# A change to a kernel

A Trainium2 kernel in raw Bass. Each change is traced through the code before it is run; then its result is given, and at the end why.

## The inputs

The reference program's inputs, by name, type and shape:

~~~text
L0_attn_x: float32 [8, 512, 256]
L0_attn_wq: float32 [256, 256]
L0_attn_wk: float32 [256, 256]
L0_attn_wv: float32 [256, 256]
L0_attn_wo: float32 [256, 256]
L0_ffn_router_w: float32 [64, 256]
L0_ffn_w_gate: float32 [64, 256, 192]
L0_ffn_w_up: float32 [64, 256, 192]
L0_ffn_w_down: float32 [64, 192, 256]
L0_ffn_ws_gate_up: float32 [256, 384]
L0_ffn_ws_down: float32 [192, 256]
L1_attn_Wq: float32 [512, 256]
L1_attn_Wkv_down: float32 [64, 256]
L1_attn_Wk_up: float32 [512, 64]
L1_attn_Wv_up: float32 [512, 64]
L1_attn_Wo: float32 [256, 512]
L1_ffn_Wq: float32 [256, 512]
L1_ffn_Wk: float32 [256, 512]
L1_ffn_Ws: float32 [256, 40]
L1_ffn_Wd: float32 [256, 40]
L1_ffn_Wv: float32 [5, 256, 64]
L1_ffn_Wo: float32 [5, 64, 256]
~~~

## The kernel

This version passes the check below. Parts that the changes do not touch are left out, as marked.

~~~python
from contextlib import ExitStack
import numpy as np
import concourse.bass as bass
from concourse import mybir
F32 = mybir.dt.float32
F32R = mybir.dt.float32r
BF16 = mybir.dt.bfloat16
I32 = mybir.dt.int32
U32 = mybir.dt.uint32
ALU = mybir.AluOpType
ACT = mybir.ActivationFunctionType
AX = mybir.AxisListType.X
P = 128
B, N, D = 8, 512, 256
T = B * N
NT = N // P
DC = D // P
EPS = 1e-5
H0, DH0 = 16, 16
GH = 4
NG = H0 // GH
QV = DH0 + 2
SL = 64
RING = 2 * GH
CLAMP = 1e-6
SURE = 1e-3
E, K, F, CAP = 64, 8, 192, 128
FC = F - P
ROW = D + E
SLOTS = E * CAP
LOW = -3.0e38
H1, DH1, R1 = 8, 64, 64
C1 = H1 * DH1 // P
SE, SEL = 5, 2
SV = SE * DH1
class Tally:
    def __init__(self, sem):
        self.sem, self.n, self.turn, self.per, self.first = sem, 0, None, 0, 0
    def add(self, n=1, back=0):
        self.n += n
        v = self.n - back
        return v if self.turn is None else self.turn * self.per + v
    def enter(self, turn, per):
        self.turn, self.per, self.first = turn, per, self.n
    def leave(self, turns):
        assert self.n - self.first == self.per, (str(self.sem), self.n - self.first, self.per)
        self.turn, self.n = None, self.first + turns * self.per
class View:
    def __init__(self, sems, per, turns):
        self.sems, self.per, self.turns = sems, per, turns
        self.t, self.turn, self.value = {}, None, None
    def tally(self, name):
        if name not in self.t:
            self.t[name] = Tally(self.sems[name.split("/")[0]])
            if self.turn is not None:
                self.t[name].enter(self.turn, self.per[name.split("/")[0]])
        return self.t[name]
    def next(self, name, n=1):
        return self.tally(name).add(n)
    def due(self, name, lag, n=1):
        self.value = self.tally(name).add(n, back=lag)
        return not (isinstance(self.value, int) and self.value <= 0)
    def all_due(self, name):
        return self.due(name, 0, 0)
    def enter(self, turn):
        self.turn = turn
        for name, t in self.t.items():
            t.enter(turn, self.per[name.split("/")[0]])
    def leave(self):
        self.turn = None
        for t in self.t.values():
# ... lines 72 to 84 stand in the diff
TO_DVE = [
# ... lines 86 to 93 stand in the diff
    (4, "late", "place_group", 0, "this"), (4, "late", "norm2", 0, "before"),
    (5, "late", "split", 2, "after"), (5, "late", "logits", 0, "before"), (5, "late", "gate_up", 0, "before"),
    (5, "late", "gate_up", 1, "before"), (5, "late", "split", 3, "after"),
    (6, "early", "gate_up", 2, "before"), (6, "early", "gate_up", 3, "before"), (6, "late", "take_group", 1, "this"),
    (6, "late", "split", 4, "after"), (6, "late", "split", 5, "after"), (6, "late", "place_group", 1, "this"),
    (7, "early", "slots", 0, "before"), (7, "late", "split", 6, "after"), (7, "late", "split", 7, "after"),
    (7, "late", "weights", 0, "before"),
]
D_PRODUCTS = ("shared", "place_group", "values", "output", "clamp_sign", "clamp_apply", "logits", "gate_up", "slots")
D_COUNT = sum(t[2] in D_PRODUCTS for t in TO_DVE) + H0
A_COUNT = len(TO_ACT)
REFILLS = 2 * PAIRS
SCATTERS = NT * K // PAIRS
PER_BATCH = dict(
    x_in=16, res_in=16, var=1, rstd=1, xn=1, signs=1, clamps=1, work_d=D_COUNT, took_d=D_COUNT, work_a=A_COUNT - REFILLS,
    refill_in=REFILLS, took_a=A_COUNT, split=PAIRS, scores=2 * H0, scores_free=2 * H0, root=H0, w=H0,
    p=H0, pv=H0, o_sb=NG, ao=1, x1=1, var2=1, rstd2=1, xn2=1, mask=1, shifted=1, exps=1,
    weights=1, slots=1, scattered=16 * NT * K, gu=1, silu=1, hid=1, acc=1,
    xn2_out=16, weights_out=16, acc_out=16,
)
def stage_one(nc, sems, sb, ps, dram, cst, TIDF):
    x_b, xn_b, pw_b, acc_b, table = dram
    ident, strict, ones16, onesf, selq, mhalf = (cst[k] for k in ("ident", "strict", "ones16", "onesf", "selq", "mhalf"))
    wqkv, wo, wrt, wgu, wdn = (cst[k] for k in ("wqkv", "wo", "wrt", "wgu", "wdn"))
    eoff, dum, koff = cst["eoff"], cst["dum"], cst["koff"]
    XL = sb("XL", [P, NT, D])
    XT = sb("XT", [P, DC, N])
    QK = sb("QK", [P, 2, PAIRS, NT, 2, QV])
    SQ = sb("SQ", [P, 2, N])
    ST = sb("ST", [P, 2, 2, 2 * NT, SL])
    QT = sb("QT", [P, PAIRS, N], F32R)
    KT = sb("KT", [P, PAIRS, N], F32R)
    V = [sb(f"VAL{i}", [P, NT, H0, DH0 + 1]) for i in range(2)]
    TT = sb("TT", [P, RING, NT, N])
    SS = sb("SS", [P, GH, NT, N])
    OS = sb("OS", [P, N])
    AO = sb("AO", [P, NT, D])
    X1 = sb("X1", [P, NT, D])
    GU = sb("GU", [P, NT, 2 * F])
    LG = sb("LG", [P, NT, E])
    MM = sb("MM", [P, NT, E])
    MK = sb("MK", [P, NT, E])
    MKB = sb("MKB", [P, NT, E], BF16)
    LS = sb("LS", [P, NT, E])
    PW = sb("PW", [P, NT, E])
    V2 = sb("V2", [P, NT, E])
    CNT = sb("CNT", [P, E])
    M8 = sb("M8", [P, NT, K])
    K8 = sb("K8", [P, NT, K])
    KO = sb("KO", [P, NT * K])
    IDX = sb("IDX", [P, NT * K], U32)
    TID = sb("TID", [P, NT], U32)
    NR = sb("NR", [P, 2, PAIRS, NT, 2])
    AM = [sb(f"AM{i}", [P, 2, PAIRS, NT, 2]) for i in range(2)]
    RR = sb("RR", [P, 2, PAIRS, NT, 2])
    MX = sb("MX", [P, 2])
    MS = sb("MS", [2, 2])
    SLOW = sb("SLOW", [P, 2])
    SLOWI = [sb(f"SLOWI{i}", [P, 1], I32) for i in range(2)]
    RI = sb("RI", [P, NT, GH])
    stat = [sb(f"stat{i}", [P, NT, 6]) for i in range(2)]
    mv = [sb(f"mv{i}", [P, NT, 2]) for i in range(2)]
    var = [sb(f"var{i}", [P, NT]) for i in range(2)]
    rstd = [sb(f"rstd{i}", [P, NT]) for i in range(2)]
    sm = sb("sm", [P, NT, 2])
    SC = [ps(f"SC{i}", [P, 2, N]) for i in range(2)]
    OB = ps("OB", [P, N])
    WKD = [ps(f"WKD{i}", [P, N]) for i in range(2)]
    WKA = ps("WKA", [P, N])
    def flags(b):
        return dict(this=0 <= b < B, before=1 <= b <= B, after=-1 <= b < B - 1, before2=2 <= b <= B + 1)
    def pipeline(cycle, first=None, last=None):
        v = View(sems, {}, 1)
        v.items = 0
        if first:
            first(v)
        for b in range(-1, B + 2):
            for p in range(PAIRS):
                cycle(v, b, b % 2, p, **flags(b))
        if last:
            last(v)
    def a_slot(v, parts, par, p, slot, **of):
        for at, s, name, i, whose in TO_ACT:
            if at == p and s == slot and of[whose]:
                parts[name](v, i, par)
    def d_tasks(v, parts, par, p, when, **of):
        for at, w, name, i, whose in TO_DVE:
            if at == p and w in when and name in parts and of[whose]:
                parts[name](v, i, par)
# ... lines 183 to 186 left out
    with block as block:
        @block.sync
        def _(sp):
            def first(v):
                sp.dma_start(XL[:], x_b[0]).then_inc(sems["x_in"], 16)
            def cycle(v, b, par, p, this, before, after, before2):
                if p == 1 and before2:
# ... lines 194 to 202 left out
                    sp.dma_start(xn_b[b - 1], XL[:]).then_inc(sems["xn2_out"], 16)
                    v.tally("xn2_out").add(16)
                if p == 6:
                    if before:
                        if v.all_due("xn2_out"):
                            sp.wait_ge(sems["xn2_out"], v.value)
                        sp.wait_ge(sems["mask"], v.next("mask"))
                    elif after:
                        sp.wait_ge(sems["signs"], b + 2)
                    if after and (not isinstance(b, int) or b + 2 < B):
                        sp.dma_start(XL[:], x_b[b + 2]).then_inc(sems["x_in"], 16)
                if p == 7 and before:
                    sp.wait_ge(sems["weights"], v.next("weights"))
                    sp.dma_start(pw_b[b - 1], PW[:]).then_inc(sems["weights_out"], 16)
            def last(v):
                for name in ("acc_out", "xn2_out", "weights_out"):
                    sp.wait_ge(sems[name], 16 * B)
            pipeline(cycle, first, last)
        @block.tensor
        def _(pe):
            def item_d(v):
                if v.due("took_d", 2):
                    pe.wait_ge(sems["took_d"], v.value)
                return bank_d(v)
            def item_a(v):
                if v.due("took_a", 1):
                    pe.wait_ge(sems["took_a"], v.value)
                return WKA
            def turned_in(v):
                if v.all_due("took_a"):
                    pe.wait_ge(sems["took_a"], v.value)
            def transposes(v, src, c0, n=P):
                bank = item_a(v)
                for j in range(NT):
                    ins = pe.transpose(bank[0:n, j * P:(j + 1) * P], src[:, j, c0:c0 + n], ident[:])
                ins.then_inc(sems["work_a"], 1)
            def product(bank, j, w, n, c0=0):
                for c in range(DC):
                    ins = pe.matmul(bank[:, c0:c0 + n], XT[:, c, j * P:(j + 1) * P], w[:, c, :],
                                    start=(c == 0), stop=(c == DC - 1))
                return ins
            def turn(v, c, par):
                if c == 0:
                    pe.wait_ge(sems["xn"], v.next("xn"))
                transposes(v, XL, c * P)
            def project(v, j, par):
                turned_in(v)
                product(item_a(v), j, wqkv[:, :, 0:2 * D], 2 * D).then_inc(sems["work_a"], 1)
            def values(v, i, par):
                turned_in(v)
                bank = item_d(v)
                product(bank, 2 * i, wqkv[:, :, 2 * D:3 * D], D)
                product(bank, 2 * i + 1, wqkv[:, :, 2 * D:3 * D], D, D).then_inc(sems["work_d"], 1)
            def clamp_sign(v, i, par):
                pe.wait_ge(sems["signs"], v.next("signs"))
                pe.transpose(item_d(v)[0:2, 0:P], MX[:], ident[:]).then_inc(sems["work_d"], 1)
            def clamp_apply(v, i, par):
                pe.wait_ge(sems["clamps"], v.next("clamps"))
                pe.matmul(item_d(v)[:, 0:2], onesf[0:2, :], MS[:], start=True, stop=True).then_inc(sems["work_d"], 1)
            def refill(v, i, par):
                pair, side = i // 2, i % 2
                if side == 0:
                    pe.wait_ge(sems["split"], v.next("split"))
                bank = item_a(v)
                for j in range(NT):
                    ins = pe.transpose(bank[:, j * P:(j + 1) * P],
                                       ST[:, pair % 2, side, 2 * j:2 * j + 2, :].rearrange("p a b -> p (a b)"), ident[:])
                ins.then_inc(sems["refill_in"], 1)
            def scores(v, pair, r):
                h2, half = r // 2, r % 2
                lo, hi = SL * h2, SL * h2 + 3 * QV
                if v.due("scores_free", 2):
                    pe.wait_ge(sems["scores_free"], v.value)
                for m in range(2):
                    mt = 2 * half + m
                    ins = pe.matmul(SC[half][:, m, :], KT[lo:hi, pair, mt * P:(mt + 1) * P], QT[lo:hi, pair, :],
                                    start=True, stop=True)
                ins.then_inc(sems["scores"], 1)
            def query_norms(v, pair):
                for h2 in range(2):
# ... lines 283 to 298 stand in the diff
                bank = item_d(v)
                for j in range(NT):
                    ins = pe.transpose(bank[:, j * P:(j + 1) * P], OS[:, j * P:(j + 1) * P], ident[:])
                ins.then_inc(sems["work_d"], 1)
            def turn_ao(v, c, par):
                if c == 0:
                    pe.wait_ge(sems["ao"], v.next("ao"))
                transposes(v, AO, c * P)
            def output(v, i, par):
                turned_in(v)
                bank = item_d(v)
                product(bank, 2 * i, wo, D)
                product(bank, 2 * i + 1, wo, D, D).then_inc(sems["work_d"], 1)
            def turn2(v, c, par):
                if c == 0:
                    pe.wait_ge(sems["xn2"], v.next("xn2"))
                transposes(v, XL, c * P)
            def logits(v, i, par):
                turned_in(v)
                bank = item_d(v)
                for j in range(NT):
                    ins = product(bank, j, wrt, E, j * E)
                ins.then_inc(sems["work_d"], 1)
            def gate_up(v, j, par):
                product(item_d(v), j, wgu, 2 * F).then_inc(sems["work_d"], 1)
            def slots(v, i, par):
                pe.wait_ge(sems["mask"], v.next("mask"))
                bank = item_d(v)
                for j in range(NT + 1):
                    for i in range(min(j + 1, NT)):
                        ins = pe.matmul(bank[:, j * E:(j + 1) * E], strict[:] if i == j else ones16[:],
                                        MKB[:, i, :], start=(i == 0), stop=(i == min(j, NT - 1)))
                ins.then_inc(sems["work_d"], 1)
            def turn_hid(v, c, par):
                if c == 0:
                    pe.wait_ge(sems["hid"], v.next("hid"))
                transposes(v, GU, c * (F - P))
            def shared(v, i, par):
                turned_in(v)
                bank = item_d(v)
                for j in (2 * i, 2 * i + 1):
                    out = bank[:, D * (j % 2):D * (j % 2) + D]
                    pe.matmul(out, XT[:, 0, j * P:(j + 1) * P], wdn[:, 0, :], start=True, stop=False)
                    ins = pe.matmul(out, XT[P - FC:P, 1, j * P:(j + 1) * P], wdn[P - FC:P, 1, :], start=False, stop=True)
                ins.then_inc(sems["work_d"], 1)
            a_parts = dict(turn=turn, project=project, refill=refill, turn_ao=turn_ao, turn2=turn2, turn_hid=turn_hid)
            d_parts = dict(values=values, clamp_sign=clamp_sign, clamp_apply=clamp_apply, place_group=place_group,
                           output=output, logits=logits, gate_up=gate_up, slots=slots, shared=shared)
# ... lines 347 to 364 stand in the diff
                if follows:
                    scores(v, ahead, 1)
                a_slot(v, a_parts, par, p, 4, **of)
                d_tasks(v, d_parts, par, p, ("late",), **of)
                a_slot(v, a_parts, par, p, 5, **of)
                a_slot(v, a_parts, par, p, 6, **of)
                if follows:
                    query_norms(v, ahead)
            pipeline(cycle)
        @block.vector
        def _(dve):
            slow = [None, None]
            def stats_of(v, x, i, name):
                for j in range(NT):
                    dve.bn_stats(stat[i][:, j, :], x[:, j, :])
                dve.drain()
                for j in range(NT):
                    dve.bn_aggr(mv[i][:, j, :], stat[i][:, j, :])
                dve.drain()
                dve.tensor_scalar(var[i][:], mv[i][:, :, 1], EPS, None, ALU.add).then_inc(sems[name], 1)
            def normalise(v, out, x, i, name, ready):
                dve.wait_ge(sems[name], v.next(name))
                for j in range(NT):
                    ins = dve.tensor_scalar(out[:, j, :], x[:, j, :], mv[i][:, j, 0:1], rstd[i][:, j:j + 1],
                                            ALU.subtract, ALU.mult)
                ins.then_inc(sems[ready], 1)
            def stats(v, i, par):
                dve.wait_ge(sems["x_in"], v.next("x_in", 16))
                stats_of(v, XL, 0, "var")
            def norm(v, i, par):
                normalise(v, XL, XL, 0, "rstd", "xn")
            def values(v, i, par):
                dve.wait_ge(sems["work_d"], v.next("work_d"))
                bank = bank_d(v)
                dve.tensor_copy(V[1 - par][:, 2 * i:2 * i + 2, :, 0:DH0].rearrange("p j h d -> p (j h) d"),
                                bank[:].rearrange("p (g d) -> p g d", d=DH0)).then_inc(sems["took_d"], 1)
            def norms(v, i, par):
                for side in range(2):
                    qk = QK[:, side].rearrange("p q j h d -> p (q j h) d")[:, :, 0:DH0]
                    sq = SQ[:].rearrange("p a (g d) -> p (a g) d", d=DH0)
                    dve.tensor_tensor(sq, qk, qk, ALU.mult)
                    dve.drain()
                    dve.tensor_reduce(NR[:, side].rearrange("p q j h -> p (q j h)"), sq, AX, ALU.add)
                    dve.drain()
                am = AM[1 - par]
                dve.tensor_scalar(am[:], NR[:], -1.0, 1.0, ALU.mult, ALU.add)
                dve.drain()
                flat = am[:].rearrange("p s q j h -> p (s q j h)")
                dve.tensor_reduce(MX[:, 0:1], flat, AX, ALU.max)
                dve.tensor_reduce(MX[:, 1:2], flat, AX, ALU.min)
                dve.drain()
                dve.tensor_scalar(MX[:, 1:2], MX[:, 1:2], -1.0, None, ALU.mult).then_inc(sems["signs"], 1)
            def clamp_sign(v, i, par):
                dve.wait_ge(sems["work_d"], v.next("work_d"))
                bank = bank_d(v)
                dve.tensor_reduce(MS[:, 0:1], bank[0:2, 0:P], AX, ALU.max).then_inc(sems["took_d"], 1)
                dve.drain()
                dve.tensor_scalar(MS[:, 1:2], MS[:, 0:1], -SURE, None, ALU.is_gt)
                dve.drain()
                dve.tensor_copy(MS[:, 0:1], MS[:, 1:2]).then_inc(sems["clamps"], 1)
            def clamp_apply(v, i, par):
                am = AM[1 - par][:].rearrange("p s q j h -> p s (q j h)")
                nr, rr = (t[:].rearrange("p s q j h -> p s (q j h)") for t in (NR, RR))
                qk = QK[:].rearrange("p s q j h d -> p s (q j h) d")
                dve.wait_ge(sems["work_d"], v.next("work_d"))
                bank = bank_d(v)
                dve.tensor_scalar(SLOW[:], bank[:, 0:2], 1.5, None, ALU.is_gt).then_inc(sems["took_d"], 1)
                dve.drain()
                dve.tensor_scalar(SLOW[:, 1:2], SLOW[:, 0:1], -1.0, 1.0, ALU.mult, ALU.add)
                dve.tensor_copy(SLOWI[1 - par][:], SLOW[:, 0:1])
                dve.drain()
                dve.tensor_scalar(rr, am, SLOW[:, 1:2], SLOW[:, 0:1], ALU.mult, ALU.add)
                dve.drain()
                dve.reciprocal(rr, rr)
                dve.drain()
                dve.tensor_scalar(rr[:, 1], rr[:, 1], -4.0, None, ALU.mult)
                dve.drain()
                dve.tensor_tensor(qk[:, 0, :, DH0], nr[:, 0], rr[:, 0], ALU.mult)
                dve.tensor_copy(qk[:, 0, :, DH0 + 1], rr[:, 0])
                dve.tensor_scalar(qk[:, 1, :, DH0], rr[:, 1], -0.5, None, ALU.mult)
                dve.scalar_tensor_tensor(qk[:, 1, :, DH0 + 1], nr[:, 1], -0.5, rr[:, 1], ALU.mult, ALU.mult)
                flat = QK[:].rearrange("p s q j h d -> p (s q j h) d")[:, :, 0:DH0]
                dve.tensor_tensor(flat, flat, RR[:].rearrange("p s q j h -> p (s q j h)").unsqueeze(2)
                                  .to_broadcast([P, NT * 2 * H0, DH0]), ALU.mult)
                dve.drain()
            def split(v, pair, par):
                if v.due("refill_in", 4, 2):
                    dve.wait_ge(sems["refill_in"], v.value)
                q, k = (QK[:, side, pair].rearrange("p j h d -> p (j h) d") for side in range(2))
                q_st, k_st = (ST[:, pair % 2, side] for side in range(2))
# ... lines 455 to 461 left out
            def room(v, h2):
                if h2 == 0 and v.due("pv", RING, 2):
                    dve.wait_ge(sems["pv"], v.value)
                if h2 == 0 and v.due("w", GH, 2):
                    dve.wait_ge(sems["w"], v.value)
            def distances_slow(v, par, pair):
                dve.wait_ge(sems["work_d"], v.next("work_d", 2))
                for h2 in range(2):
                    dve.tensor_scalar(SQ[:, h2, :], bank_d(v)[:], -1.0, 1.0, ALU.mult, ALU.add).then_inc(sems["took_d"], 1)
                dve.drain()
                for h2 in range(2):
                    h = 2 * pair + h2
                    tt, ss = TT[:, h % RING], SS[:, h % GH]
                    room(v, h2)
                    for half in range(2):
                        dve.wait_ge(sems["scores"], v.next("scores"))
                        for m in range(2):
                            mt = 2 * half + m
                            dve.tensor_scalar(ss[:, mt, :], SQ[:, h2, :], AM[par][:, 1, pair, mt, h2:h2 + 1], CLAMP,
                                              ALU.mult, ALU.max)
                            dve.drain()
                            dve.reciprocal(ss[:, mt, :], ss[:, mt, :])
                            dve.drain()
                            dve.scalar_tensor_tensor(tt[:, mt, :], SC[half][:, m, :], 0.0, ss[:, mt, :], ALU.max, ALU.mult)
                            dve.drain()
                            ins = dve.scalar_tensor_tensor(ss[:, mt, :], tt[:, mt, :], 2.0, tt[:, mt, :], ALU.add, ALU.mult)
                            dve.drain()
                        ins.then_inc(sems["scores_free"], 1)
            def distances(v, par, pair):
                for h2 in range(2):
                    h = 2 * pair + h2
                    tt, ss = TT[:, h % RING], SS[:, h % GH]
# ... lines 494 to 502 left out
                        dve.wait_ge(sems["work_d"], v.next("work_d", 2))
                        dve.sem_inc(sems["took_d"], 2)
            def scores(v, par, pair):
                if pair == 0:
                    slow[par] = dve.value_load(SLOWI[par][0:1, 0:1])
                kept, items = {k: t.n for k, t in v.t.items()}, v.items
                with dve.If(slow[par] > 0):
                    distances_slow(v, par, pair)
# ... lines 511 to 513 left out
                with dve.Else():
                    distances(v, par, pair)
                v.items = items + 2
                dve.drain()
            def take_group(v, g, par):
                dve.wait_ge(sems["pv"], v.next("pv/groups", GH))
                dve.tensor_copy(OS[:], OB[:]).then_inc(sems["o_sb"], 1)
            def place_group(v, g, par):
                dve.wait_ge(sems["work_d"], v.next("work_d"))
                bank = bank_d(v)
                view = bank[:].rearrange("p (j r d) -> p j r d", j=NT, r=GH)
                dve.reciprocal(RI[:], view[:, :, :, DH0])
                dve.drain()
                out = AO[:].rearrange("p j (h d) -> p j h d", d=DH0)[:, :, GH * g:GH * g + GH, :]
                for j in range(NT):
                    ins = dve.tensor_tensor(out[:, j], view[:, j, :, 0:DH0],
                                            RI[:, j, :].unsqueeze(2).to_broadcast([P, GH, DH0]), ALU.mult)
                ins.then_inc(sems["took_d"], 1)
# ... lines 532 to 537 left out
                dve.wait_ge(sems["work_d"], v.next("work_d"))
                x1 = X1[:, 2 * i:2 * i + 2, :].rearrange("p j d -> p (j d)")
                dve.tensor_tensor(x1, x1, bank_d(v)[:], ALU.add).then_inc(sems["took_d"], 1)
# ... lines 541 to 543 left out
            def norm2(v, i, par):
                if v.due("xn2_out", 16, 16):
# ... lines 546 to 548 left out
                dve.wait_ge(sems["work_d"], v.next("work_d"))
                bank = bank_d(v)
                dve.tensor_copy(LG[:], bank[:, 0:NT * E].rearrange("p (j e) -> p j e", e=E)).then_inc(sems["took_d"], 1)
# ... lines 552 to 563 left out
                dve.wait_ge(sems["work_d"], v.next("work_d"))
                dve.tensor_copy(GU[:, j, :], bank_d(v)[:, 0:2 * F]).then_inc(sems["took_d"], 1)
# ... lines 566 to 568 left out
            def slots(v, i, par):
                dve.wait_ge(sems["work_d"], v.next("work_d"))
# ... lines 571 to 576 left out
                   .then_inc(sems["took_d"], 1)
# ... lines 578 to 597 left out
                if v.due("scattered", 16 * NT * K, 16 * NT * K):
# ... lines 599 to 604 left out
            def weights(v, i, par):
                dve.wait_ge(sems["exps"], v.next("exps"))
                if v.due("weights_out", 16, 16):
# ... lines 608 to 619 left out
                dve.wait_ge(sems["work_d"], v.next("work_d"))
                x1 = X1[:, 2 * i:2 * i + 2, :].rearrange("p j d -> p (j d)")
                dve.tensor_tensor(x1, x1, bank_d(v)[:], ALU.add).then_inc(sems["took_d"], 1)
# ... lines 623 to 625 left out
            parts = dict(stats=stats, norm=norm, values=values, norms=norms, clamp_sign=clamp_sign, clamp_apply=clamp_apply,
                         split=split, take_group=take_group, place_group=place_group, output=output, stats2=stats2,
                         norm2=norm2, logits=logits, gate_up=gate_up, slots=slots, weights=weights, shared=shared)
            def first(v):
                dve.memset(CNT[:], 0.0)
                dve.memset(ST[:], 0.0)
                dve.memset(OB[:], 0.0)
                for i in range(2):
                    dve.memset(V[i][:], 1.0)
                dve.drain()
            def cycle(v, b, par, p, **of):
                if of["this"]:
                    scores(v, par, p)
                d_tasks(v, parts, par, p, ("early", "late"), **of)
            pipeline(cycle, first)
        @block.scalar
        def _(act):
            def root(v, h):
                act.wait_ge(sems["scores_free"], v.next("scores_free", 2))
                act.activation(SS[:, h % GH], SS[:, h % GH], ACT.Sqrt).then_inc(sems["root"], 1)
            def logarithm(v, h):
                act.wait_ge(sems["w"], v.next("w"))
                act.activation(TT[:, h % RING], TT[:, h % RING], ACT.Ln, bias=1.0)
            def numerator(v, h):
                act.drain()
                act.activation(TT[:, h % RING], TT[:, h % RING], ACT.Exp, scale=-1.0).then_inc(sems["p"], 1)
# ... lines 652 to 654 left out
            def project(v, j, par):
                act.wait_ge(sems["work_a"], v.next("work_a"))
                act.activation(QK[:, :, :, j, :, 0:DH0].rearrange("p s q h d -> p (s q) h d"),
                               WKA[:].rearrange("p (g h d) -> p g h d", h=2, d=DH0), ACT.Copy).then_inc(sems["took_a"], 1)
            def refill(v, i, par):
                act.wait_ge(sems["refill_in"], v.next("refill_in"))
                act.activation((QT, KT)[i % 2][:, i // 2, :], WKA[:], ACT.Copy).then_inc(sems["took_a"], 1)
            parts = dict(turn=to_xt, turn_ao=to_xt, turn2=to_xt, turn_hid=to_xt, project=project, refill=refill)
            def cycle(v, b, par, p, **of):
                roots = of["this"] if p else of["before"]
                numerators = of["this"] if p > 1 else of["before"]
                h_root, h_num = 2 * ((p - 1) % PAIRS), 2 * ((p - 2) % PAIRS)
                a_slot(v, parts, par, p, 0, **of)
                if roots:
                    root(v, h_root)
                a_slot(v, parts, par, p, 1, **of)
                if roots:
                    root(v, h_root + 1)
                a_slot(v, parts, par, p, 2, **of)
                if p == 7 and of["before"]:
# ... lines 675 to 679 left out
                a_slot(v, parts, par, p, 3, **of)
                if numerators:
                    numerator(v, h_num)
                a_slot(v, parts, par, p, 4, **of)
                if numerators:
                    logarithm(v, h_num + 1)
                a_slot(v, parts, par, p, 5, **of)
                if numerators:
                    numerator(v, h_num + 1)
                if p == 6 and of["before"]:
                    act.wait_ge(sems["shifted"], v.next("shifted"))
                    act.activation(LS[:], LS[:], ACT.Exp).then_inc(sems["exps"], 1)
                a_slot(v, parts, par, p, 6, **of)
            pipeline(cycle)
        @block.gpsimd
        def _(pool):
# ... lines 696 to 698 left out
            def add_root(v, h):
                pool.wait_ge(sems["root"], v.next("root"))
                tt = TT[:, h % RING].rearrange("p a b -> p (a b)")
                ss = SS[:, h % GH].rearrange("p a b -> p (a b)")
# ... lines 703 to 707 left out
            def cycle(v, b, par, p, this, before, after, before2):
                if this if p else before:
                    for h2 in range(2):
                        add_root(v, 2 * ((p - 1) % PAIRS) + h2)
# ... lines 712 to 715 left out
                if p < PAIRS - 1 and before2:
                    scatter(v, SCATTERS * (p + 1))
                if p == PAIRS - 1 and before:
# ... lines 719 to 728 left out
def stage_two(nc, sems, sb, ps, dram, ident):
# ... lines 730 to 751 left out
    def experts(eng, first, step, last):
# ... lines 753 to 756 left out
        with eng.Fori(0, TURNS) as turn:
            v.enter(turn)
            for u in range(UN):
                step(v, UN * turn + UN + u, u, True, True)
# ... lines 761 to 764 left out
    with nc.Block() as block:
        @block.sync
        def _(sp):
            def step(v, e, u, before, after):
                if v.due("y", UN):
# ... lines 770 to 776 left out
        def _(pool):
# ... lines 778 to 782 left out
            def add(v, u):
                if v.due("added", 16, 16):
# ... lines 785 to 803 left out
        def _(pe):
# ... lines 805 to 820 left out
            def down(v, u):
                pe.wait_ge(sems["he"], v.next("he"))
                if v.due("ys", 2):
# ... lines 824 to 840 left out
        def _(act):
            def step(v, e, u, before, after):
                act.wait_ge(sems["gu_e"], v.next("gu_e"))
                if v.due("h_e", 2):
# ... lines 845 to 847 left out
                if v.due("y", 2):
# ... lines 849 to 853 left out
        def _(dve):
# ... lines 855 to 860 left out
            def weigh(v, e, u):
                dve.wait_ge(sems["y"], v.next("y"))
                if v.due("added", 32, 16):
# ... lines 864 to 875 left out
            def step(v, e, u, before, after):
# ... lines 877 to 882 left out
                if v.due("h_tr", 2):
# ... lines 884 to 911 left out
def stage_three(nc, sems, sb, ps, dram, w, ident):
# ... lines 913 to 949 left out
    S = [ps(f"S{i}", [P, N]) for i in range(2)]
# ... lines 951 to 961 left out
    def passes(eng, parts, unit=None, begin=None, end=None, ends_turn=None):
# ... lines 963 to 985 left out
        with eng.Fori(0, TURNS) as turn:
            v.enter(turn)
            run(1, 2, 2, (turn + 1, OUT_1), (turn + 1, PREP_2), (turn, OUT_2),
                (turn + 1, STREAM))
            run(2, 1, 1, (turn + 3, PREP_1))
# ... lines 991 to 1000 left out
    with nc.Block() as block:
# ... lines 1002 to 1043 left out
        def _(pe):
            def item(v, reader):
                name = "free_" + reader.lower()
                if v.due(name, 1):
# ... lines 1048 to 1137 left out
            def turn(v, u):
# ... lines 1139 to 1142 left out
            def attend(v, kind, u):
                h, j = u // NT, u % NT
                if j == 0:
                    if v.due("head", 2):
                        pe.wait_ge(sems["head"], v.value)
                    if kind == 2:
                        pe.wait_ge(sems["vh"], v.next("vh"))
                pe.wait_ge(sems["in_" + "da"[u % 2]], v.next("in_" + "da"[u % 2]))
                for m in range(NT):
                    ins = pe.matmul(OP[h % 2][:, j, 0:DH1], PT[u % 2][:, m, :], VN[kind][:, m, h * DH1:(h + 1) * DH1],
                                    start=(m == 0), stop=(m == NT - 1))
                ins.then_inc(sems["pv_" + "da"[u % 2]], 1)
# ... lines 1155 to 1157 left out
            def unit(v, kind, u, before, after):
                turn(v, u)
# ... lines 1160 to 1163 left out
                if u > 0:
                    attend(v, kind, u - 1)
                elif before:
                    attend(v, before, UNITS - 1)
            def end(v, kind):
                attend(v, kind, UNITS - 1)
# ... lines 1170 to 1181 left out
        def _(act):
# ... lines 1183 to 1193 left out
            def numerators(v, u):
                h, j = u // NT, u % NT
                if j == 0:
                    if v.due("head", 2):
                        act.wait_ge(sems["head"], v.value)
                act.wait_ge(sems["peak"], v.next("peak"))
                if u % 2 == 0:
                    if v.due("turned_d", 1):
# ... lines 1202 to 1206 left out
            def unit(v, kind, u, before, after):
# ... lines 1208 to 1211 left out
                if u % 2:
                    act.wait_ge(sems["turned_a"], v.next("turned_a"))
                    if v.due("pv_a", 1):
# ... lines 1215 to 1224 left out
        def _(dve):
# ... lines 1226 to 1236 left out
            def stats(v, second, b):
# ... lines 1238 to 1240 left out
                if v.due("normed", 1):
# ... lines 1242 to 1277 left out
            def choose(v, i, b):
# ... lines 1279 to 1294 left out
                if i == 3:
                    count = CN[:].rearrange("p (j s h) e -> p j s h e", j=NT, s=2)
                    if v.due("vh", H1, H1):
# ... lines 1298 to 1309 left out
            def close(v, kind, h):
# ... lines 1311 to 1313 left out
                if kind == 2:
                    if v.due("gadd", 2):
# ... lines 1316 to 1321 left out
            def unit(v, kind, u, before, after):
# ... lines 1323 to 1326 left out
                if u % 2 == 0:
                    dve.wait_ge(sems["turned_d"], v.next("turned_d"))
                    if v.due("pv_d", 1):
# ... lines 1330 to 1408 left out
        sems = {n: top.enter_context(nc.semaphore(n)) for n in names}
# ... lines 1410 to 1445 left out
def setup(nc, sems, sb, cst, tidf, weights, dram):
# ... lines 1447 to 1450 left out
    with ExitStack() as own:
# ... lines 1452 to 1455 left out
        with nc.Block() as block:
# ... lines 1457 to 1475 left out
            def _(pool):
# ... lines 1477 to 1488 left out
                for r in (DH0, DH0 + 2 * QV, SL + DH0, SL + DH0 + 2 * QV):
# ... lines 1490 to 1508 left out
def kernel(**inputs):
# ... lines 1510 to 1532 left out
    build(nc, *args.values(), l1w, out)
    r = _run(nc, [arrays], core_ids=[0])
    return r.results[0]["out"]
~~~

## The check

Each version is built for the chip and then run in the instruction-level simulator with its race detector on. The run must end, and the outputs must be finite and agree with the reference within bounds. A version can fail by a data race, a semaphore race, a deadlock, NaN or inf, wrong values, a read of memory that it has not written, or a refusal by the build. The simulator fills memory that was never written with NaN and refuses most reads of bytes that still belong to an earlier tile. The race detector takes semaphore waits and drains, with what follows from them, as order. Queue order serves between TensorE's matmuls and transposes, except in the row-tile case below; on another engine it does not order a compute instruction's write after an earlier compute instruction's read, whatever the distance. It also counts as data races, when nothing orders them, two engines on one PSUM bank and 32-partition quadrant, reads included; two matmuls from different row tiles of one tiling mode into one bank and quadrant; and two Pool instructions in which different Q7 cores both read or both write the same 16 partitions, the cores being counted from each operand's start partition. A wait on an engine's compute instruction covers its earlier compute instructions. Most reads of SBUF or PSUM bytes last written under another tensor's name are refused, padding included.

## Change 1, to the kernel above

~~~diff
--- before.py
+++ after.py
@@ -72,13 +72,13 @@
             t.leave(self.turns)
 PAIRS = H0 // 2
 TO_ACT = [
-    (0, 3, "turn_hid", 0, "before2"), (0, 4, "turn_hid", 1, "before2"),
-    (0, 5, "refill", 12, "this"), (0, 6, "refill", 13, "this"), (1, 0, "refill", 14, "this"), (1, 1, "refill", 15, "this"),
-    (1, 3, "turn", 0, "after"), (1, 4, "turn", 1, "after"),
-    (1, 5, "project", 0, "after"), (1, 6, "project", 1, "after"), (2, 0, "project", 2, "after"), (2, 1, "project", 3, "after"),
-    (3, 3, "turn_ao", 0, "before"), (3, 4, "turn_ao", 1, "before"),
-    (5, 0, "refill", 0, "after"), (5, 1, "refill", 1, "after"), (5, 2, "refill", 2, "after"),
-    (5, 3, "turn2", 0, "before"), (5, 4, "turn2", 1, "before"), (5, 5, "refill", 3, "after"),
+    (0, 1, "turn_hid", 0, "before2"), (0, 2, "turn_hid", 1, "before2"),
+    (0, 4, "refill", 12, "this"), (0, 5, "refill", 13, "this"), (0, 6, "refill", 14, "this"), (1, 0, "refill", 15, "this"),
+    (1, 1, "turn", 0, "after"), (1, 2, "turn", 1, "after"),
+    (1, 4, "project", 0, "after"), (1, 5, "project", 1, "after"), (1, 6, "project", 2, "after"), (2, 0, "project", 3, "after"),
+    (3, 1, "turn_ao", 0, "before"), (3, 2, "turn_ao", 1, "before"),
+    (5, 0, "refill", 0, "after"), (5, 1, "turn2", 0, "before"), (5, 2, "turn2", 1, "before"),
+    (5, 3, "refill", 1, "after"), (5, 4, "refill", 2, "after"), (5, 5, "refill", 3, "after"),
     (6, 0, "refill", 4, "after"), (6, 1, "refill", 5, "after"), (6, 3, "refill", 6, "after"), (6, 4, "refill", 7, "after"),
     (7, 0, "refill", 8, "after"), (7, 1, "refill", 9, "after"), (7, 3, "refill", 10, "after"), (7, 4, "refill", 11, "after"),
 ]
@@ -86,8 +86,8 @@
     (0, "late", "stats", 0, "after"), (0, "late", "take_group", 2, "before"), (0, "late", "place_group", 2, "before"),
     (0, "late", "norm", 0, "after"),
     (1, "early", "shared", 0, "before2"), (1, "early", "shared", 1, "before2"),
-    (2, "early", "values", 0, "after"), (2, "early", "values", 1, "after"), (2, "late", "take_group", 3, "before"),
-    (2, "late", "norms", 0, "after"), (2, "late", "place_group", 3, "before"), (2, "late", "clamp_sign", 0, "after"),
+    (2, "late", "take_group", 3, "before"), (2, "late", "place_group", 3, "before"), (2, "late", "values", 0, "after"),
+    (2, "late", "norms", 0, "after"), (2, "late", "values", 1, "after"), (2, "late", "clamp_sign", 0, "after"),
     (3, "early", "clamp_apply", 0, "after"), (3, "late", "output", 0, "before"), (3, "late", "output", 1, "before"),
     (3, "late", "stats2", 0, "before"),
     (4, "late", "take_group", 0, "this"), (4, "late", "split", 0, "after"), (4, "late", "split", 1, "after"),
@@ -283,16 +283,20 @@
                     lo, hi = SL * h2, SL * h2 + 3 * QV
                     pe.matmul(item_d(v)[:], selq[lo:hi, :], QT[lo:hi, pair, :], start=True, stop=True)\
                         .then_inc(sems["work_d"], 1)
-            def attend(v, par, pair):
-                if pair % 2 == 0 and v.due("o_sb", 1):
-                    pe.wait_ge(sems["o_sb"], v.value)
-                pe.wait_ge(sems["p"], v.next("p", 2))
-                for mt in range(NT):
-                    for h in (2 * pair, 2 * pair + 1):
-                        r = 32 * (h % GH)
-                        ins = pe.matmul(OB[r:r + DH0 + 1, :], V[par][:, mt, h, :], TT[:, h % RING, mt, :],
-                                        start=(mt == 0), stop=(mt == NT - 1))
-                ins.then_inc(sems["pv"], 2)
+            def attend(v, par, p, mt, this, before, **of):
+                if not (this if p >= 3 else before):
+                    return
+                pair, values_of = ((p - 3) % PAIRS, V[par if p >= 3 else 1 - par])
+                if mt == 0:
+                    if pair % 2 == 0 and v.due("o_sb", 1):
+                        pe.wait_ge(sems["o_sb"], v.value)
+                    pe.wait_ge(sems["p"], v.next("p", 2))
+                for h in (2 * pair, 2 * pair + 1):
+                    r = 32 * (h % GH)
+                    ins = pe.matmul(OB[r:r + DH0 + 1, :], values_of[:, mt, h, :], TT[:, h % RING, mt, :],
+                                    start=(mt == 0), stop=(mt == NT - 1))
+                if mt == NT - 1:
+                    ins.then_inc(sems["pv"], 2)
             def place_group(v, g, par):
                 if v.all_due("o_sb"):
                     pe.wait_ge(sems["o_sb"], v.value)
@@ -347,18 +351,18 @@
             def cycle(v, b, par, p, **of):
                 follows = of["this"] if p < PAIRS - 1 else of["after"]
                 ahead = (p + 1) % PAIRS
+                attend(v, par, p, 0, **of)
                 a_slot(v, a_parts, par, p, 0, **of)
                 if of["this"]:
                     scores(v, p, 2)
-                a_slot(v, a_parts, par, p, 1, **of)
+                attend(v, par, p, 1, **of)
                 if of["this"]:
                     scores(v, p, 3)
-                if p >= 3 and of["this"]:
-                    attend(v, par, p - 3)
-                if p < 3 and of["before"]:
-                    attend(v, 1 - par, p + PAIRS - 3)
+                d_tasks(v, d_parts, par, p, ("early",), **of)
+                a_slot(v, a_parts, par, p, 1, **of)
+                attend(v, par, p, 2, **of)
                 a_slot(v, a_parts, par, p, 2, **of)
-                d_tasks(v, d_parts, par, p, ("early",), **of)
+                attend(v, par, p, 3, **of)
                 if follows:
                     scores(v, ahead, 0)
                 a_slot(v, a_parts, par, p, 3, **of)
~~~

### Trace

1. The diff, hunk by hunk.
 - `TO_ACT`: the slots of `turn_hid`, `refill` 1, 2, 12 to 15, `turn`, `project`, `turn_ao` and `turn2` move. These touch WKA, XT, QK, QT/KT, and `work_a`, `refill_in`, `took_a`.
 - `TO_DVE` at p=2: `values` goes from early to late, after `place_group` 3, and `norms` now stands between `values` 0 and `values` 1. These touch WKD, V, QK, SQ, NR, MX, and `work_d`, `took_d`, `signs`.
 - PE `attend`: one call per `mt`. It touches OB, V, TT, and `p`, `o_sb`, `pv`.
 - PE `cycle`: the quarters of `attend` are interleaved with scores and slots. The early D tasks move ahead of slot 1.

2. Counts. `TO_ACT` still has 16 refills, 2 `turn_hid`, 2 `turn`, 4 `project`, 2 `turn_ao` and 2 `turn2`, so `A_COUNT` is 28 and `work_a` gets 12 per batch. The D products are the same set. In `attend`, `v.next("p", 2)` runs once per pair and `o_sb` once per even pair (`mt == 0`), and `pv` rises by 2 once (`mt == NT - 1`). Nothing drifts.

3. Arguments and index of `attend`. Flags arrive as `**of`, with `after` and `before2` absorbed by the callee. For p=0,1,2 the pair is (p-3)%8 = 5,6,7 with `V[1 - par]`, as before; for p=3..7 it is 0..4 with `V[par]`. At b=-1 nothing runs; at b=8 only p<3 does.

4. Does splitting the accumulation break a group in OB? Pair 0 writes partitions 0-16 and 32-48, pair 1 writes 64-80 and 96-112. Each head has its own quadrant, and `start` clears only the quadrants written, as the Trainium skill's PSUM page states for trn2. The matmuls now in between go to SC, WKA or WKD, which are other banks. The group stays whole.

5. OB against the reader `take_group`. For an even pair, `o_sb` with lag 1 is waited at mt=0, before any of its four quarters. `take_group` waits `pv/groups` by GH, met only after mt=3 of the odd pair. At p=4 mt=3 precedes PE's late `place_group` 0, whose `all_due("o_sb")` asks 1 in the first batch. The same holds at p=6, 0 and 2.

6. Does V get overwritten under `attend`? At p=2 pair 7 of batch b-1 reads `V[1 - par]`, the buffer that `values` fills for b+1. Early tasks now sit between quarters 1 and 2, which would be unsafe. But `values` has become "late", after quarter 3 and slot 4. The `work_d` increment rides on a later PE product and DVE waits for it before its copy. MATMULs complete in program order by the Trainium skill's TensorE page, so the V reads have ended. Closed for both halves.

7. Order of D items at p=2. PE late: `place_group` 3, `values` 0, `values` 1, `clamp_sign`. DVE: `take_group`, `place_group`, `values` 0, `norms`, `values` 1, `clamp_sign`. Removing the tasks that are not products gives the same sequence, so `bank_d` agrees. With lag 2, `values` 1 needs `place_group` taken, and `clamp_sign` needs `values` 0 taken. `clamp_sign` on PE needs `signs`, from `norms`, which does not wait for PE's `clamp_sign`. No loop.

8. `norms` has no wait of its own on ACT's QK writes. Is it still ordered? `project` 3 is at (2,0). PE `values` 0 runs `turned_in`, which waits `took_a` for every item issued, `project` 3 included; DVE waits `work_d` for `values` 0 before `norms`. Having only one `values` ahead is enough. The sync engine's use of `signs` before reloading XL also holds: both `turn` reads precede `values` 0 on PE.

9. DVE hazards in the new order. RI was last read in cycle 0, with drains since. SQ and NR were last used before the `dve.drain()` ending `scores` or `clamp_apply`. `values` 1 touches V only; MX is rewritten after PE's previous `clamp_sign` was awaited. No undrained pair appears.

10. XT, one batch around. `turn_hid` (0,1),(0,2); `shared` (1 early) now before slot 1; `turn` (1,1),(1,2); `project` (1,4) to (2,0); `values` (2 late); `turn_ao` (3,1),(3,2); `output` (3 late); `turn2` (5,1),(5,2); `logits` and `gate_up` through (6 early). Each rewriting ACT copy waits for `work_a` from a transpose issued after the last reader. The early move is what keeps `shared` ahead of `turn`. Readers of new data run `turned_in`; `gate_up` follows `logits`.

11. QK, ST, QT/KT. `project` (1,4) overwrites QK after ACT took `refill` 14, for which PE waited on the last split. `refill` 1 moves to (5,3), and DVE's split 2 waits for pair 0's refills. PE reaches slot 3 needing only pair 5's scores work and `took_a` from cycle 5. Split 3 waits for `refill` 3 at (5,5); DVE serves `logits` and `gate_up` first, so PE gets past its late tasks. Pair 7's refills end at (1,0), long before cycle 6 uses them, and splits 0 and 1 at (4 late) find them issued.

12. Can `attend` at the head of cycle p deadlock? It waits `p` of pair p-3, produced in ACT cycle p-1. That needs PE slots through 5 of cycle p-1, all issued, the roots of pair p-2, and pool's `w`. DVE supplies pair p-2 from scores issued by PE cycle p-2. DVE's pair p needs `pv` of pair p-4, raised at mt=3 of cycle p-1. No wait reaches forward into PE cycle p.

13. Early tasks now precede more PE work. `clamp_apply` at p=3 waits `clamps` from DVE cycle 2 and, by lag 2, the first `query_norms` item of pair 3. DVE takes that within pair 3, whose r=2 and r=3 scores PE has already issued. `shared` at p=1 and `gate_up` at p=6 behave alike.

14. Earlier slots against their sources. Slot 1 sits between ACT's two roots. `turn` (1,1) needs `xn` from DVE cycle 0, `turn_ao` needs `ao` after `place_group` 3, `turn2` (5,1) needs `xn2` from DVE cycle 4: each an earlier cycle. `turn_hid` at (0,1) needs `hid`, whose producer is left out. Were it after pool's cycle-0 `add_root`, ACT's second root would wait on slot 1 and close a cycle. The printed lines show no such placement; "gate_up" 3 finishes at p=6 and ACT has a `p == 7` block for `before`.

15. PE row tiles. `scores` r=2 and r=3 both start at row 64 and go to different SC banks, with full-height `attend` between them in OB. Bank reuse in SC and WKD still passes through `scores_free` and `took_d`. No unguarded pair in one bank.

16. Weighing. Every printed order closes. The riskiest new access is the write of `V[1 - par]` at p=2 beside the quartered `attend` of pair 7; DVE's `wait_ge(sems["work_d"], ...)` on the late `values` product closes it. The residual risk is the unseen producer of `hid`. The forecast is that the version passes.

Verdict before the run: it passes the check (chance of passing: 86 in 100).

### Result

The version passed the check. It also gave the right result on a Trainium2 chip.

## Why change 1 passed

A near version failed with a data race:

~~~text
RaceCondition: Single-core race (core 0)
WRITE(VAL0) without proper synchronization with prior op READ(VAL0) which is PE instruction #387, but this WRITE is only synchronized with PE instructions through #386.
Prior Instruction I-785 :  PE Matmult out=[dt.float32@OB_set+32768:[[512, 17], [1, 512]]] in=[dt.float32@TT_set+13312:[[16384, 128], [1, 512]], dt.float32@VAL0_set+782:[[1088, 128], [1, 17]]] start_tensor_calc=False stop_tensor_calc=False tile_size=(128, 32) tile_position=(0, 64) 
Current Instruction I-5210 : DVE TensorCopy wait:S[work_d]>=35 out=[dt.float32@VAL0_set+544:[[1088, 128], [17, 32], [1, 16]]] in=[dt.float32@WKD1_set:[[512, 128], [1, 512]]]  update:S[took_d]++1
~~~

From that version to this one:

~~~diff
--- before.py
+++ after.py
@@ -87,6 +87,6 @@
     (0, "late", "norm", 0, "after"),
     (1, "early", "shared", 0, "before2"), (1, "early", "shared", 1, "before2"),
-    (2, "early", "values", 0, "after"), (2, "early", "values", 1, "after"), (2, "late", "take_group", 3, "before"),
-    (2, "late", "norms", 0, "after"), (2, "late", "place_group", 3, "before"), (2, "late", "clamp_sign", 0, "after"),
+    (2, "late", "take_group", 3, "before"), (2, "late", "place_group", 3, "before"), (2, "late", "values", 0, "after"),
+    (2, "late", "norms", 0, "after"), (2, "late", "values", 1, "after"), (2, "late", "clamp_sign", 0, "after"),
     (3, "early", "clamp_apply", 0, "after"), (3, "late", "output", 0, "before"), (3, "late", "output", 1, "before"),
     (3, "late", "stats2", 0, "before"),
~~~

The weak point is V. At p=2, `attend` for pair 7 of the earlier batch reads `V[1 - par]`, and DVE `values` writes that same buffer for the next batch. The change spreads `attend` over four calls and puts the PE early tasks between mt=1 and mt=2. It stays right because `(2, "late", "values", 0, "after")` and `(2, "late", "values", 1, "after")` place both products behind mt=3. DVE's `work_d` wait on a product therefore covers every V read.

The near version kept both as "early". Its message shows this. The write at VAL0+544 is `values` 1, since 544 = 2 × 16 × 17, and it fills mt 2 and 3. The read at VAL0+782 is 46 × 17, so mt=2 and head 14, and 32 × (14 % 4) = 64 matches `tile_position=(0, 64)`. That matmul is PE #387, while the wait `work_d>=35` covers only through #386: the read was issued just after the product whose increment DVE awaited.

The deciding rule, from the check and the message, is that a wait on an engine's compute instruction covers its earlier compute instructions, never later ones. The Trainium skill's TensorE page supports it with matmuls completing in program order.

The trace in hindsight. Step 6 decided it: it named the early placement as unsafe between the quarters and closed it with the late `values` and the `work_d` wait. The near version's race is exactly that hazard, in its second half. Step 14 rested on a left-out line, the producer of `hid`; the finished run settles that no deadlock arises there. Step 12 also leaned on partly unprinted pool code for `w`, and the pass settles its order for this run. The chip result was right as well.

To carry over. When an accumulation is split and other work of its engine is placed between the parts, check for each buffer it reads that the instruction whose semaphore releases the next writer is still the last part's last matmul or is issued after it.
